# Second layer's bias loads: separate semaphores for column and row biases, with the row loads queued after the first weight

A Trainium2 kernel in raw Bass, reviewed for correctness before it was run.

## The reference

~~~python
import numpy as np
import jax
import jax.numpy as jnp
def _softmax(x, axis=-1):
    return jax.nn.softmax(x, axis=axis)
def _gelu(x):
    return jax.nn.gelu(x, approximate=True)
def _silu(x):
    return jax.nn.silu(x)
def _sigmoid(x):
    return jax.nn.sigmoid(x)
def _layernorm(x, axis=-1, eps=1e-05):
    m = jnp.mean(x, axis=axis, keepdims=True)
    v = jnp.var(x, axis=axis, keepdims=True)
    return (x - m) / jnp.sqrt(v + eps)
def _scatter_add(tgt, idx, src, axis=0):
    return tgt.at[idx].add(src)
def _segment_sum(src, seg, n):
    return jax.ops.segment_sum(src, seg, n)
kernel_name = 'mk_flamingo_gated_d2_seqx_r4_b6da94'
def setup_inputs(seed: int=0):
    np.random.seed(seed)
    _w = jnp.asarray
    def _rec_inputs():
        import jax
        import jax.numpy as jnp
        _rk = jax.random.key(seed)
        x = -0.0005207 + 1.001 * jax.random.normal(jax.random.fold_in(_rk, 1), (4, 512, 512), jnp.float32)
        _lenS = 512 - jax.random.randint(jax.random.fold_in(_rk, 7), (4,), 0, max(1, 512 // 4) + 1, jnp.int32)
        _lenS2 = 512 - jax.random.randint(jax.random.fold_in(_rk, 8), (4,), 0, max(1, 512 // 4) + 1, jnp.int32)
        _ctx_2048P = jax.random.normal(jax.random.fold_in(_rk, 11), (4, 16, 512), jnp.float32)
        _ctx_2048c = jax.random.dirichlet(jax.random.fold_in(_rk, 511), 0.3 * jnp.ones((16,), jnp.float32), (4, 512))
        _ctx_2048t = jnp.einsum('bsk,bkd->bsd', _ctx_2048c, _ctx_2048P)
        _ctx_2048t = _ctx_2048t * jax.lax.rsqrt(jnp.mean(jnp.square(_ctx_2048t)) + 1e-12) * 0.953939
        ctx_2048 = -0.000514642 + 1.00011 * (_ctx_2048t + 0.3 * jax.random.normal(jax.random.fold_in(_rk, 611), (4, 512, 512), jnp.float32))
        _validS = jnp.arange(512)[None, :] < _lenS[:, None]
        _validS2 = jnp.arange(512)[None, :] < _lenS2[:, None]
        _causal = jnp.tril(jnp.ones((512, 512), dtype=bool))
        mask_BxSxS2_ff0 = jnp.where(jnp.ones((4, 512, 512), dtype=bool), 0.0, -1000000000.0).astype(jnp.float32)
        _g = jax.random.normal(jax.random.fold_in(_rk, 9001), (2, 2), jnp.float32)
        _g = jnp.sign(_g) * jnp.maximum(jnp.abs(_g), 1.0) + (_g == 0) * 1.0
        g_xattn = _g[0]
        g_ffn = _g[1]
        return (x, ctx_2048, mask_BxSxS2_ff0, g_xattn, g_ffn)
    x, ctx_2048, mask_BxSxS2_ff0, g_xattn, g_ffn = _rec_inputs()
    def _L0_xattn_setup():
        import jax, jax.numpy as jnp
        import numpy as np
        from math import sqrt
        key = jax.random.key(seed)
        kq, kk, kv = jax.random.split(key, 3)
        B, D, N = (8, 128, 512)
        Q = jax.random.normal(kq, (B, D, N), dtype=jnp.float32)
        K = jax.random.normal(kk, (B, D, N), dtype=jnp.float32)
        V = jax.random.normal(kv, (B, D, N), dtype=jnp.float32)
        return {'Q': Q, 'K': K, 'V': V}
    _L0_xattn_all = _L0_xattn_setup()
    _L0_xattn_in = {k: v for k, v in _L0_xattn_all.items() if k in ()}
    del _L0_xattn_all
    def _L0_ffn_setup():
        import jax, jax.numpy as jnp
        import numpy as np
        B, L, D = (4, 1024, 512)
        DF = 4 * D
        CAPACITY_RATIO = 0.5
        key = jax.random.key(seed)
        ks = jax.random.split(key, 4)
        s = 0.02
        return {'x': jax.random.normal(ks[0], (B, L, D), dtype=jnp.float32), 'w_r': jax.random.normal(ks[1], (D,), dtype=jnp.float32) * s, 'b_r': jnp.zeros((), dtype=jnp.float32), 'w1': jax.random.normal(ks[2], (D, DF), dtype=jnp.float32) * s, 'b1': jnp.zeros((DF,), dtype=jnp.float32), 'w2': jax.random.normal(ks[3], (DF, D), dtype=jnp.float32) * s, 'b2': jnp.zeros((D,), dtype=jnp.float32)}
    _L0_ffn_all = _L0_ffn_setup()
    _L0_ffn_in = {k: v for k, v in _L0_ffn_all.items() if k in ('w_r', 'b_r', 'w1', 'b1', 'w2', 'b2')}
    del _L0_ffn_all
    def _L1_xattn_setup():
        import jax, jax.numpy as jnp
        import numpy as np
        NUM_HEADS = 16
        EPS = 1e-08
        def _dyn_quant(x):
            s = jnp.maximum(jnp.max(jnp.abs(x), axis=-1, keepdims=True) / 127.0, EPS)
            q = jnp.clip(jnp.round(x / s), -127.0, 127.0)
            return (q, s)
        def _quant_weight(w):
            s = jnp.maximum(jnp.max(jnp.abs(w), axis=1, keepdims=True) / 127.0, EPS)
            q = jnp.clip(jnp.round(w / s), -127.0, 127.0)
            return (q, s)
        def _w8a8_linear(x, w, b):
            qx, sx = _dyn_quant(x)
            qw, sw = _quant_weight(w)
            y = jnp.einsum('bnc,oc->bno', qx, qw) * (sx * sw[:, 0])
            return y + b
        key = jax.random.key(seed)
        ks = jax.random.split(key, 9)
        B, N, L, C = (2, 1024, 128, 512)
        sc = 0.02
        return {'x': jax.random.normal(ks[0], (B, N, C), jnp.float32), 'cond': jax.random.normal(ks[1], (B, L, C), jnp.float32), 'mask': jnp.zeros((B, N, L), jnp.float32), 'wq': jax.random.normal(ks[2], (C, C), jnp.float32) * sc, 'bq': jnp.zeros((C,), jnp.float32), 'wk': jax.random.normal(ks[3], (C, C), jnp.float32) * sc, 'bk': jnp.zeros((C,), jnp.float32), 'wv': jax.random.normal(ks[4], (C, C), jnp.float32) * sc, 'bv': jnp.zeros((C,), jnp.float32), 'wo': jax.random.normal(ks[5], (C, C), jnp.float32) * sc, 'bo': jnp.zeros((C,), jnp.float32)}
    _L1_xattn_all = _L1_xattn_setup()
    _L1_xattn_in = {k: v for k, v in _L1_xattn_all.items() if k in ('wq', 'bq', 'wk', 'bk', 'wv', 'bv', 'wo', 'bo')}
    del _L1_xattn_all
    def _L1_ffn_setup():
        import jax, jax.numpy as jnp
        import numpy as np
        D_MODEL = 512
        D_FF = 2048
        def _act_quant(x):
            scale = 127.0 / jnp.clip(jnp.max(jnp.abs(x), axis=-1, keepdims=True), 1e-05)
            xq = jnp.clip(jnp.round(x * scale), -128.0, 127.0) / scale
            return x + jax.lax.stop_gradient(xq - x)
        def _weight_quant(w):
            scale = 1.0 / jnp.clip(jnp.mean(jnp.abs(w)), 1e-05)
            wq = jnp.clip(jnp.round(w * scale), -1.0, 1.0) / scale
            return w + jax.lax.stop_gradient(wq - w)
        def _bitlinear(x, w):
            return jnp.einsum('bsd,fd->bsf', _act_quant(x), _weight_quant(w))
        key = jax.random.key(seed)
        k_x, k_w1, k_w2 = jax.random.split(key, 3)
        x = jax.random.normal(k_x, (4, 1024, D_MODEL), dtype=jnp.float32)
        W1 = jax.random.normal(k_w1, (D_FF, D_MODEL), dtype=jnp.float32) / np.sqrt(D_MODEL)
        W2 = jax.random.normal(k_w2, (D_MODEL, D_FF), dtype=jnp.float32) / np.sqrt(D_FF)
        return {'x': x, 'W1': W1, 'W2': W2}
    _L1_ffn_all = _L1_ffn_setup()
    _L1_ffn_in = {k: v for k, v in _L1_ffn_all.items() if k in ('W1', 'W2')}
    del _L1_ffn_all
    return {'x': x, 'ctx_2048': ctx_2048, 'mask_BxSxS2_ff0': mask_BxSxS2_ff0, 'g_xattn': g_xattn, 'g_ffn': g_ffn, 'L0_ffn_w_r': _L0_ffn_in['w_r'], 'L0_ffn_b_r': _L0_ffn_in['b_r'], 'L0_ffn_w1': _L0_ffn_in['w1'], 'L0_ffn_b1': _L0_ffn_in['b1'], 'L0_ffn_w2': _L0_ffn_in['w2'], 'L0_ffn_b2': _L0_ffn_in['b2'], 'L1_xattn_wq': _L1_xattn_in['wq'], 'L1_xattn_bq': _L1_xattn_in['bq'], 'L1_xattn_wk': _L1_xattn_in['wk'], 'L1_xattn_bk': _L1_xattn_in['bk'], 'L1_xattn_wv': _L1_xattn_in['wv'], 'L1_xattn_bv': _L1_xattn_in['bv'], 'L1_xattn_wo': _L1_xattn_in['wo'], 'L1_xattn_bo': _L1_xattn_in['bo'], 'L1_ffn_W1': _L1_ffn_in['W1'], 'L1_ffn_W2': _L1_ffn_in['W2']}
def reference(x, ctx_2048, mask_BxSxS2_ff0, g_xattn, g_ffn, L0_ffn_w_r, L0_ffn_b_r, L0_ffn_w1, L0_ffn_b1, L0_ffn_w2, L0_ffn_b2, L1_xattn_wq, L1_xattn_bq, L1_xattn_wk, L1_xattn_bk, L1_xattn_wv, L1_xattn_bv, L1_xattn_wo, L1_xattn_bo, L1_ffn_W1, L1_ffn_W2):
    import jax
    import jax.numpy as jnp
    def _L0_xattn_ref(Q, K, V):
        import jax, jax.numpy as jnp
        import numpy as np
        from math import sqrt
        dk = Q.shape[1]
        x = jnp.einsum('bdn,bdm->bnm', Q, K) / sqrt(dk)
        score = jax.nn.sigmoid(x)
        out = jnp.einsum('bvn,bnm->bvm', V, score)
        return out
    def _L0_ffn_ref(x, w_r, b_r, w1, b1, w2, b2):
        import jax, jax.numpy as jnp
        import numpy as np
        B, L, D = (4, 1024, 512)
        DF = 4 * D
        CAPACITY_RATIO = 0.5
        b, l, d = x.shape
        k = int(l * CAPACITY_RATIO)
        scores = jnp.einsum('bld,d->bl', x, w_r) + b_r
        _, idx = jax.lax.top_k(scores, k)
        x_sel = jnp.take_along_axis(x, idx[:, :, None], axis=1)
        h = jax.nn.gelu(jnp.einsum('bkd,df->bkf', x_sel, w1) + b1)
        out_sel = jnp.einsum('bkf,fd->bkd', h, w2) + b2
        batch_ix = jnp.arange(b)[:, None]
        out = jnp.zeros_like(x).at[batch_ix, idx].set(out_sel)
        return out
    def _L1_xattn_ref(x, cond, mask, wq, bq, wk, bk, wv, bv, wo, bo):
        import jax, jax.numpy as jnp
        import numpy as np
        NUM_HEADS = 16
        EPS = 1e-08
        def _dyn_quant(x):
            s = jnp.maximum(jnp.max(jnp.abs(x), axis=-1, keepdims=True) / 127.0, EPS)
            q = jnp.clip(jnp.round(x / s), -127.0, 127.0)
            return (q, s)
        def _quant_weight(w):
            s = jnp.maximum(jnp.max(jnp.abs(w), axis=1, keepdims=True) / 127.0, EPS)
            q = jnp.clip(jnp.round(w / s), -127.0, 127.0)
            return (q, s)
        def _w8a8_linear(x, w, b):
            qx, sx = _dyn_quant(x)
            qw, sw = _quant_weight(w)
            y = jnp.einsum('bnc,oc->bno', qx, qw) * (sx * sw[:, 0])
            return y + b
        B, N, C = x.shape
        L = cond.shape[1]
        H = NUM_HEADS
        D = C // H
        inv_sqrt_d = np.float32(1.0 / np.sqrt(D))
        q = _w8a8_linear(x, wq, bq).reshape(B, N, H, D).transpose(0, 2, 1, 3)
        k = (cond @ wk.T + bk).reshape(B, L, H, D).transpose(0, 2, 1, 3)
        v = (cond @ wv.T + bv).reshape(B, L, H, D).transpose(0, 2, 1, 3)
        scores = jnp.einsum('bhnd,bhld->bhnl', q, k) * inv_sqrt_d + mask[:, None]
        attn = jax.nn.softmax(scores, axis=-1)
        o = jnp.einsum('bhnl,bhld->bhnd', attn, v)
        o = o.transpose(0, 2, 1, 3).reshape(B, N, C)
        return _w8a8_linear(o, wo, bo)
    def _L1_ffn_ref(x, W1, W2):
        import jax, jax.numpy as jnp
        import numpy as np
        D_MODEL = 512
        D_FF = 2048
        def _act_quant(x):
            scale = 127.0 / jnp.clip(jnp.max(jnp.abs(x), axis=-1, keepdims=True), 1e-05)
            xq = jnp.clip(jnp.round(x * scale), -128.0, 127.0) / scale
            return x + jax.lax.stop_gradient(xq - x)
        def _weight_quant(w):
            scale = 1.0 / jnp.clip(jnp.mean(jnp.abs(w)), 1e-05)
            wq = jnp.clip(jnp.round(w * scale), -1.0, 1.0) / scale
            return w + jax.lax.stop_gradient(wq - w)
        def _bitlinear(x, w):
            return jnp.einsum('bsd,fd->bsf', _act_quant(x), _weight_quant(w))
        h = jax.nn.silu(_bitlinear(x, W1))
        return _bitlinear(h, W2)
    x = x + jnp.tanh(g_xattn[0]) * _L0_xattn_ref(_layernorm(x, axis=-1), ctx_2048, ctx_2048)
    x = x + jnp.tanh(g_ffn[0]) * _L0_ffn_ref(_layernorm(x, axis=-1), L0_ffn_w_r, L0_ffn_b_r, L0_ffn_w1, L0_ffn_b1, L0_ffn_w2, L0_ffn_b2)
    x = x + jnp.tanh(g_xattn[1]) * _L1_xattn_ref(_layernorm(x, axis=-1), ctx_2048, mask_BxSxS2_ff0, L1_xattn_wq, L1_xattn_bq, L1_xattn_wk, L1_xattn_bk, L1_xattn_wv, L1_xattn_bv, L1_xattn_wo, L1_xattn_bo)
    x = x + jnp.tanh(g_ffn[1]) * _L1_ffn_ref(_layernorm(x, axis=-1), L1_ffn_W1, L1_ffn_W2)
    return x
_drawn_inputs = setup_inputs
def setup_inputs(seed=0):
    import zlib
    import numpy as np
    out = dict(_drawn_inputs(seed))
    spreads = {'g_ffn': (-1.0, 0.6),
     'L0_ffn_b1': (0.0, 0.8),
     'L0_ffn_b2': (0.0, 0.8),
     'L1_xattn_bq': (0.0, 0.8),
     'L1_xattn_bk': (0.0, 2.0),
     'L1_xattn_bv': (0.0, 0.8),
     'L1_xattn_bo': (0.0, 0.754)}
    factors = {'L0_ffn_w_r': 5.246,
     'L0_ffn_w1': 4.133,
     'L0_ffn_w2': 3.842,
     'L1_xattn_wq': 8.0,
     'L1_xattn_wk': 8.0,
     'L1_xattn_wv': 5.131,
     'L1_xattn_wo': 4.603,
     'L1_ffn_W1': 2.846,
     'L1_ffn_W2': 2.733}
    for name, (base, spread) in spreads.items():
        noise = np.random.default_rng([zlib.crc32(name.encode()), seed]).standard_normal(out[name].shape)
        drawn = base * np.exp(spread * noise) if base else spread * noise
        out[name] = jnp.asarray(drawn.astype(out[name].dtype))
    for name, factor in factors.items():
        out[name] = (out[name] * factor).astype(out[name].dtype)
    return out
~~~

## The kernel before

This version passed the check below.

Parts that the change does not touch are left out, as marked.

~~~python
from contextlib import ExitStack
import concourse.bass as bass
from concourse import mybir
F32 = mybir.dt.float32
BF16 = mybir.dt.bfloat16
I32 = mybir.dt.int32
F32R = mybir.dt.float32r
FP8 = mybir.dt.float8e4
ALU = mybir.AluOpType
ACT = mybir.ActivationFunctionType
AX = mybir.AxisListType
P = 128
LN_EPS = 1e-5
W8_EPS = 1e-8
BIT_EPS = 1e-5
QMAX = 127.0
ROUND = 1.5 * 2.0 ** 23
RSQRT_SEED = 0x5F3759DF
NEWTON_STEPS = 3
LOWEST = 3.0e38
def rows(ap, b):
    return ap[b].rearrange("(t p) c -> p t c", p=P)
# ... lines 23 to 52 left out
def gated_decoder(
    nc: bass.Bass, x, ctx_in, mask, g_xattn, g_ffn, w_r, b_r, w1, b1, w2, b2,
    wq, bq, wk, bk, wv, bv, wo, bo, bw1, bw2, x_mid, out,
):
    with ExitStack() as ctx:
        sh = Shared()
        C = x.shape[2]
        def sb(name, shape, dt=F32):
            return ctx.enter_context(nc.sbuf_tensor(name, shape, dt))
# ... lines 62 to 68 left out
        sh.psum = [ctx.enter_context(nc.psum_tensor(f"psum{i}", [P, 512], F32)) for i in range(8)]
        sh.psum_b = [t[:, :].bitcast(BF16) for t in sh.psum]
        sh.x2_stored = ctx.enter_context(nc.semaphore("x2_stored"))
        sh.front = nc.sbuf_base
        layer0(nc, sh, x, ctx_in, g_xattn, g_ffn, w_r, b_r, w1, b1, w2, b2, wq, wk, wv, wo, x_mid)
        layer1(nc, sh, x_mid, ctx_in, mask, bq, bk, bv, bo, bw1, bw2, out)
def layer0(nc, sh, x, ctx_in, g_xattn, g_ffn, w_r, b_r, w1, b1, w2, b2, wq, wk, wv, wo, x_mid):
    B, S, C = x.shape
    DF = w1.shape[1]
    T = S // P
    CT_ = C // P
    FT = DF // P
    PAIRS = FT // 2
    KEEP = S // 2
    JT = KEEP // P
    SIG_SCALE = float(S) ** -0.5
# ... lines 85 to 87 left out
    with ExitStack() as ctx:
        def sb(name, shape, dt=F32):
            return ctx.enter_context(nc.sbuf_tensor(name, shape, dt))
# ... lines 91 to 95 left out
        def sem(name):
            return ctx.enter_context(nc.semaphore(name))
        K = 1024
# ... lines 99 to 141 left out
        RING = 8
# ... lines 143 to 196 left out
        LN_LINKS = 2 * T + 3 + 3 * NEWTON_STEPS
        CHAIN_A = LN_LINKS
        CHAIN_B = LN_LINKS + 3 * T
        with nc.Block() as block:
# ... lines 201 to 256 left out
            def _(act):
                act.dma_start(gates[:, 0:2], g_xattn.partition_broadcast(P)).then_inc(gates_loaded, 16)
                act.dma_start(gates[:, 2:4], g_ffn.partition_broadcast(P)).then_inc(gates_loaded, 16)
                act.dma_start(w_r_row[:, :], w_r.partition_broadcast(P)).then_inc(consts_loaded, 16)
                act.dma_start(b_r_col[:, :], b_r.partition_broadcast(P)).then_inc(consts_loaded, 16)
                act.dma_start(b2_row[:, :], b2.partition_broadcast(P)).then_inc(consts_loaded, 16)
                act.dma_start(b1_col[:, :], b1.rearrange("(f p) -> p f", p=P),
                              allow_slow_non_contiguous=True).then_inc(consts_loaded, 16)
                def context_highs(b):
                    act.wait_ge(c_loaded, b * 16 + 16)
# ... lines 267 to 293 left out
                with act.Fori(0, B - 1) as b:
                    cross_attend(b, True)
                cross_attend(B - 1, False)
                def spread_scores(b, bank):
# ... lines 298 to 334 left out
                with act.Fori(0, B - 1) as b:
                    feed_forward(b, True)
                feed_forward(B - 1, False)
            @block.tensor
            def _(pe):
# ... lines 340 to 376 left out
                with pe.Fori(0, B - 1) as b:
                    cross_attend(b, True)
                cross_attend(B - 1, False)
                def gather(b, banks):
# ... lines 381 to 444 left out
                with pe.Fori(0, B - 1) as b:
                    feed_forward(b, True)
                feed_forward(B - 1, False)
            @block.vector
            def _(dve):
# ... lines 450 to 522 left out
                def whole_weights():
                    link = Link(dve, chain_w, 0, 0)
                    dve.wait_ge(xsel_psum, 4 * B)
                    for i in range(2):
                        w = w_in[1 + i]
                        dve.wait_ge(w_loaded[1 + i], 16)
                        link(dve.tensor_reduce(sh.w_amax[:, i, :], w[:, :, :], AX.X, ALU.max, apply_absolute_value=True))
                        link(dve.tensor_scalar(sh.w_scale[:, i, :], sh.w_amax[:, i, :], 1.0 / QMAX, W8_EPS,
                                               ALU.mult, ALU.max))
# ... lines 532 to 566 left out
                with dve.Fori(0, B - 1) as b:
                    cross_attend(b, True)
                cross_attend(B - 1, False)
                gathered_highs(0, psum[0:4])
                residual(B - 1)
                with dve.Fori(0, B - 1) as b:
                    feed_forward(b, True)
                feed_forward(B - 1, False)
def layer1(nc, sh, x_mid, ctx_in, mask, bq, bk, bv, bo, bw1, bw2, out):
    B, S, C = x_mid.shape
    DF = bw1.shape[0]
    T = S // P
    CT_ = C // P
    FT = DF // P
    FQ = DF // 512
    HEADS = 16
    HD = C // HEADS
    HPG = P // HD
    GROUPS = HEADS // HPG
    UNITS = GROUPS * HPG * T
    Q_SCALE = float(HD) ** -0.5
    ident, ident_b, ones, psum, psum_b = sh.ident, sh.ident_b, sh.ones, sh.psum, sh.psum_b
    gate_x1, gate_f1 = sh.gates[:, 1:2], sh.gates[:, 3:4]
    with ExitStack() as ctx:
        def sb(name, shape, dt=F32):
            return ctx.enter_context(nc.sbuf_tensor(name, shape, dt))
# ... lines 593 to 597 left out
        def sem(name):
            return ctx.enter_context(nc.semaphore(name))
        K = 1024
# ... lines 601 to 608 left out
        xres_at = region("xres_at", 8 * K)
        bv_row = sb("bv_row", [P, C])
        bo_row = sb("bo_row", [P, C])
        bq_col = sb("bq_col", [P, CT_])
        bk_col = sb("bk_col", [P, CT_])
# ... lines 614 to 632 left out
        mv = sb("mv2", [P, T, 2])
        var = sb("var2", [P, T])
        rstd = sb("rstd2", [P, T])
        nr_a = sb("nr_a2", [P, T])
        nr_b = sb("nr_b2", [P, T])
        rstd_q = sb("rstd_q", [P, T])
        shift_q = sb("shift_q", [P, T])
        scale_q = sb("scale_q", [P, T])
        inv_q = sb("inv_q", [P, T])
        held = sb("held", [P, 16])
        amax = sb("amax", [P, T])
        scale = sb("scale", [P, T])
        inv = sb("inv", [P, T])
        gscale = sb("gscale", [P, T])
        h_unit = sb("h_unit", [P, T])
        h_amax = sb("h_amax", [P, T])
        h_part = sb("h_part", [P, FQ])
        h_inv = sb("h_inv", [P, T])
        h_scale = sb("h_scale", [P, T])
        qxT = sb("qxT", [P, CT_, S], BF16)
        vv = sb("vv", [P, T, C])
        neg_max = sb("neg_max", [P, UNITS])
        prob_sum = sb("prob_sum", [P, T, HEADS])
        prob_inv = sb("prob_inv", [P, T, HEADS])
        probs_at = region("probs_at", 8 * K)
        probs = at("probs", [P, 4, S], F32, probs_at)
        k4 = at("k4", [P, HEADS, S], F32R, k4_at)
        q4 = at("q4", [P, HEADS, S], F32R, q4_at)
        probsT = at("probsT", [P, 2, HPG, T, 2 * P], F32, arena)
        c_in0 = at("c_in20", [P, T, C], F32, arena + 16 * K)
        c_in = at("c_in2", [P, T, C], F32, x_at)
        ctxT = at("ctxT2", [P, CT_, S], F32, arena + 24 * K)
        k_hi = at("k_hi", [P, CT_, S], F32R, arena)
        k_lo = at("k_lo", [P, CT_, S], F32R, arena + 8 * K)
        q_hi0 = at("q_hi0", [P, CT_, S], F32R, arena)
        q_lo0 = at("q_lo0", [P, CT_, S], F32R, arena + 8 * K)
        q_hi = at("q_hi", [P, CT_, S], F32R, probs_at)
        q_lo = at("q_lo", [P, CT_, S], F32R, m_at)
        xnq = at("xnq", [P, T, C], F32, q4_at)
        qxq = at("qxq", [P, T, C], BF16, q4_at + 8 * K)
        qxqT = at("qxqT", [P, CT_, S], BF16, q4_at + 12 * K)
        hact = at("hact", [P, 2, DF], F32, arena)
        hq = at("hq", [P, 2, DF], BF16, arena + 16 * K)
        hqT = at("hqT", [P, 2, FT, P], BF16, arena + 24 * K)
        wv_in, wq_in, wo_in, wk_in = [at(f"w_in2{i}", [P, CT_, C], F32, q4_at + 8 * K * i) for i in range(4)]
        w_whole = at("w_whole2", [P, 2, CT_, C], BF16, q4_at + 40 * K)
        BWC = FT * C // 4
        bw_in = [at("bw_in0", [P, 4, BWC], F32, k4_at), at("bw_in1", [P, 4, BWC], F32, q4_at)]
        bw_whole = [at(f"bw_whole{k}", [P, BWC], BF16, (xres_at, probs_at)[k // 2] + 4 * K * (k % 2)) for k in range(4)]
        magnitudes = [at(f"magnitudes{k}", [P, BWC], BF16, m_at + 4 * K * k) for k in range(2)]
        biases_loaded = sem("biases_loaded")
        bq_ready = sem("bq_ready")
        chain1 = sem("chain1")
        linear_psum = sem("linear_psum")
        linear_act_ready = sem("linear_act_ready")
        linear_dve_ready = sem("linear_dve_ready")
        bw_loaded = [[sem(f"bw{i + 1}_loaded_{k}") for k in range(4)] for i in range(2)]
        magnitude_ready = sem("magnitude_ready")
        last_magnitude_ready = sem("last_magnitude_ready")
        bw_sum_psum = sem("bw_sum_psum")
        bw_inv_ready = sem("bw_inv_ready")
        bw_rounding = sem("bw_rounding")
        bw_whole_ready = sem("bw_whole_ready")
        bwT_psum = sem("bwT_psum")
        bwT_ready = [sem("bwT_ready_even"), sem("bwT_ready_odd")]
        x_loaded = sem("x_loaded2")
        c_loaded = sem("c_loaded2")
        m_loaded = sem("m_loaded")
        chain2 = sem("chain2")
        ctxT_psum = sem("ctxT_psum2")
        ctxT_ready = sem("ctxT_ready2")
        k_psum = sem("k_psum")
        k_hi_ready = sem("k_hi_ready")
        k_lo_ready = sem("k_lo_ready")
        k_stacked = sem("k_stacked")
        v_psum = sem("v_psum")
        v_ready = sem("v_ready")
        qx_ready = sem("qx_ready")
        sx_ready = sem("sx_ready")
        sxrow_psum = sem("sxrow_psum")
        sxrow_ready = sem("sxrow_ready")
        qxT_psum = sem("qxT_psum")
        qxT_ready = sem("qxT_ready")
        q_psum = sem("q_psum")
        q_scaled = sem("q_scaled")
        q_hi_ready = sem("q_hi_ready")
        q_lo_ready = sem("q_lo_ready")
        q_stacked = [sem("q_stacked_0"), sem("q_stacked_1")]
        x_used = sem("x_used")
        rstd_q_ready = sem("rstd_q_ready")
        xnq_ready = sem("xnq_ready")
        inv_q_ready = sem("inv_q_ready")
        xnq_rounding = sem("xnq_rounding")
        qxq_ready = sem("qxq_ready")
        out_scaled = sem("out_scaled")
        x3_ready = sem("x3_ready")
        score_psum = sem("score_psum2")
        masked_ready = sem("masked_ready")
        probs_ready = sem("probs_ready")
        pT_psum = sem("pT_psum")
        pT_ready = [sem("pT_ready_even"), sem("pT_ready_odd")]
# ... lines 734 to 749 left out
        LAG = 3
        SCORE_BANKS, TURN_BANKS = 3, 3
        HALF = 2 * P
        HG = 2 * GROUPS
        UH = UNITS // HG
        STACKS = HPG * 4
        STEPS = UNITS + LAG + UH + 3
        CONTEXT_BANKS = (0, 1, 2, 4)
# ... lines 758 to 765 left out
        LN_LINKS = 2 * T + 3 + 3 * NEWTON_STEPS
        FIRST_LINKS = LN_LINKS + T + 3 + T
        Q_LINKS = LN_LINKS + 2
        CHAIN2 = Q_LINKS + HG + 3 + T + 1 + LN_LINKS + T + 4 + T + 5 * T + FQ - 2
        def layer_norm(dve, link, src):
            layer_norm_stats(dve, link, src, stats)
            layer_norm_root(dve, link, stats, mv, var, rstd, nr_a, nr_b)
        def bwT_bank(i, n):
            return psum_b[n % 3][:, :].rearrange("p (a b) -> p a b", a=(2, 8)[i])
        def bwT_half(i, n):
            k, half = divmod(n, 2)
            if i == 0:
                return bw1T[:, 2 * half:2 * half + 2, 512 * k:512 * (k + 1)]
            return bw2T[:, 8 * half:8 * half + 8, P * k:P * (k + 1)]
        with nc.Block() as block:
            @block.gpsimd
            def _(pool):
                def batch(b, more):
                    for t in range(T):
                        pool.wait_ge(out_scaled, b * T + t + 1)
                        pool.tensor_tensor(xres[:, t, :], xres[:, t, :], xn[:, t, :], ALU.add).then_inc(x3_ready, 1)
                    if more:
                        pool.wait_ge(xnq_rounding, b * T + T)
                        pool.tensor_tensor(held[:, 12:13], ones[:, 0:1], ones[:, 0:1], ALU.add)
                        for t in range(T):
                            pool.tensor_scalar(qxq[:, t, :], xnq[:, t, :], -ROUND, None, ALU.add).then_inc(qxq_ready, 1)
                with pool.Fori(0, B - 1) as b:
                    batch(b, True)
                batch(B - 1, False)
            @block.sync
            def _(sp):
                def load_context(b, c_in):
                    sp.dma_start(c_in[:, :, :], rows(ctx_in, b)).then_inc(c_loaded, 16)
                def stack_keys(b):
                    sp.wait_ge(k_hi_ready, b * CT_ + CT_)
                    sp.wait_ge(k_lo_ready, b * CT_ + CT_)
                    for g, part in enumerate((k_hi, k_lo, k_hi, k_lo)):
                        for r in range(HPG):
                            sp.dma_start(k4[HD * g:HD * (g + 1), r::HPG, :].bitcast(F32),
                                         part[HD * r:HD * (r + 1), :, :].bitcast(F32)).then_inc(k_stacked, 16)
                def stack_queries(b, q_hi, q_lo):
                    for half in range(2):
                        sp.wait_ge(q_hi_ready, b * CT_ + 2 * half + 2)
                        sp.wait_ge(q_lo_ready, b * CT_ + 2 * half + 2)
                        for g, part in enumerate((q_hi, q_hi, q_lo, q_lo)):
                            for r in range(HPG):
                                heads = slice(2 * half * HPG + r, 2 * (half + 1) * HPG, HPG)
                                sp.dma_start(q4[HD * g:HD * (g + 1), heads, :].bitcast(F32),
                                             part[HD * r:HD * (r + 1), 2 * half:2 * half + 2, :].bitcast(F32)
                                             ).then_inc(q_stacked[half], 16)
                load_context(0, c_in0)
                sp.dma_start(x_in[:, :, :], rows(x_mid, 0)).then_inc(x_loaded, 16)
                sp.dma_start(bv_row[:, :], bv.partition_broadcast(P)).then_inc(biases_loaded, 16)
                sp.dma_start(bo_row[:, :], bo.partition_broadcast(P)).then_inc(biases_loaded, 16)
                sp.dma_start(bq_col[:, :], bq.rearrange("(c p) -> p c", p=P),
                             allow_slow_non_contiguous=True).then_inc(biases_loaded, 16)
                sp.dma_start(bk_col[:, :], bk.rearrange("(c p) -> p c", p=P),
                             allow_slow_non_contiguous=True).then_inc(biases_loaded, 16)
                for k in range(4):
                    sp.dma_start(bw_in[0][:, k, :].rearrange("p (t c) -> p t c", t=FT // 4),
                                 bw1[BWC // C * P * k:BWC // C * P * (k + 1), :].rearrange("(t p) c -> p t c", p=P)
                                 ).then_inc(bw_loaded[0][k], 16)
                sp.wait_ge(linear_psum, 4 * CT_)
                for k in range(4):
                    sp.dma_start(bw_in[1][:, k, :], bw2[P * k:P * (k + 1), :]).then_inc(bw_loaded[1][k], 16)
                sp.wait_ge(sh.x2_stored, 16 * B)
                sp.wait_ge(magnitude_ready, 7)
                sp.dma_start(m_in[:, :, :], rows(mask, 0)).then_inc(m_loaded, 16)
                sp.wait_ge(bw_whole_ready, 4)
                stack_keys(0)
                sp.wait_ge(bw_whole_ready, 8)
                stack_queries(0, q_hi0, q_lo0)
                with sp.Fori(0, B - 1) as b:
                    sp.wait_ge(x_used, b * T + T)
                    load_context(b + 1, c_in)
                    sp.wait_ge(ctxT_psum, (b + 2) * CT_)
                    sp.dma_start(x_in[:, :, :], rows(x_mid, b + 1)).then_inc(x_loaded, 16)
                    stack_keys(b + 1)
                    stack_queries(b + 1, q_hi, q_lo)
                    for half in range(2):
                        sp.wait_ge(q_stacked[half], (b + 2) * 16 * STACKS)
                    sp.dma_start(m_in[:, :, :], rows(mask, b + 1)).then_inc(m_loaded, 16)
                    sp.wait_ge(x_done, b * T + T + 1)
                    sp.dma_start(rows(out, b), xres[:, :, :]).then_inc(out_stored, 16)
                sp.wait_ge(x_done, B * T + 1)
                sp.dma_start(rows(out, B - 1), xres[:, :, :]).then_inc(out_stored, 16)
                sp.wait_ge(out_stored, 16 * B + 1)
            @block.scalar
            def _(act):
                for c in range(CT_):
                    act.wait_ge(linear_psum, c + 1)
                    act.copy(wqT[:, c, :], psum_b[c][:, 0:C]).then_inc(linear_act_ready, 1)
                for c in range(CT_):
                    act.wait_ge(linear_psum, 2 * CT_ + c + 1)
                    act.copy(wkT[:, c, :], psum[c][:, :]).then_inc(linear_act_ready, 1)
                act.wait_ge(linear_psum, 4 * CT_ + 1)
                act.copy(swo_row[:, :], psum[0][:, :]).then_inc(linear_act_ready, 1)
                def magnitude(i, k):
                    n = 4 * i + k
                    act.wait_ge(bw_loaded[i][k], 16)
                    if n >= 2:
                        act.wait_ge(magnitude_ready, n - 1)
                    act.activation(magnitudes[n % 2][:, :], bw_in[i][:, k, :], ACT.Abs,
                                   accum_out=bw_part[:, i, k:k + 1]).then_inc(magnitude_ready, 1)
                def round_chunk(i, k):
                    act.wait_ge(bw_inv_ready, i + 1)
                    act.activation(bw_in[i][:, k, :], bw_in[i][:, k, :], ACT.Identity, scale=bw_inv[:, i:i + 1],
                                   bias=round_col[:, 0:1]).then_inc(bw_rounding, 1)
                def turned_bw(i):
                    for n in range(1, 8, 2):
                        act.wait_ge(bwT_psum, 8 * i + n + 1)
                        act.activation(bwT_half(i, n), bwT_bank(i, n), ACT.Sign, saturate=False).then_inc(bwT_ready[1], 1)
                def turned_context(b):
# ... lines 879 to 927 left out
                            if u >= 4:
                                act.wait_ge(pT_psum, b * UNITS + u - 3)
                            act.activation(probs[:, u % 4, :], psum[u % SCORE_BANKS][:, :], ACT.Exp, scale=-1.0,
                                           bias=neg_max[:, u:u + 1],
                                           accum_out=prob_sum[:, nt, h:h + 1]).then_inc(probs_ready, 1)
                        hg = past_half_group(s, 1)
                        if hg is not None:
                            act.wait_ge(av_psum, b * HG + hg + 1)
                            act.copy(attnT[:, hg % 2, :], psum[6 + hg % 2][:, 0:HALF]).then_inc(av_ready, 1)
                def hidden(b, t):
                    for f in range(FQ):
                        act.wait_ge(h_psum, (b * T + t) * FQ + f + 1)
                        if t >= 2 and f == 0:
                            act.wait_ge(hq_ready, b * T + t - 1)
                        act.activation(hact[:, t % 2, 512 * f:512 * f + 512], psum[2 + f][:, :], ACT.Silu,
                                       scale=h_unit[:, t:t + 1]).then_inc(h_ready, 1)
                def round_hidden(b, t):
                    act.wait_ge(h_inv_ready, b + 1)
                    act.activation(hact[:, t % 2, :], hact[:, t % 2, :], ACT.Identity, scale=h_inv[:, t:t + 1],
                                   bias=round_col[:, 0:1]).then_inc(h_rounding, 1)
                def hidden_turned(b, t, banks):
                    for i in banks:
                        act.wait_ge(hqT_psum, (b * T + t) * 2 + i + 1)
                        act.copy(hqT[:, t % 2, 8 * i:8 * i + 8, :], psum_b[i][:, :]).then_inc(hqT_act_ready, 1)
                def batch(b, more):
                    attend(b, more)
                    if more:
                        key_highs(b + 1, range(2))
                    turned_rows(3 * b + 1)
                    if more:
                        normed_queries(b)
                        key_highs(b + 1, range(2, CT_))
                        rounded_queries(b)
                        query_scales(b + 1)
                        turned_rows(3 * b + 2, qxqT)
                        turned_rows(3 * b + 3)
                        query_highs(b + 1, q_hi)
                        act.wait_ge(k_stacked, (b + 2) * 16 * STACKS)
                    else:
                        turned_rows(3 * b + 2)
                    hidden(b, 0)
                    hidden(b, 1)
                    hidden(b, 2)
                    hidden_turned(b, 0, range(2))
                    hidden(b, 3)
                    hidden_turned(b, 1, range(2))
                    round_hidden(b, 2)
                    hidden_turned(b, 2, range(1))
                    hidden_turned(b, 3, range(1))
                turned_context(0)
                act.wait_ge(biases_loaded, 64)
                act.mul(bq_col[:, :], bq_col[:, :], Q_SCALE).then_inc(bq_ready, 1)
                for c in range(CT_):
                    magnitude(0, c)
                    key_highs(0, (c,))
                query_scales(0)
                turned_rows(0)
                round_chunk(0, 1)
                round_chunk(0, 3)
                for k in range(3):
                    magnitude(1, k)
                turned_bw(0)
                act.wait_ge(bq_ready, 1)
                round_chunk(1, 1)
                round_chunk(1, 3)
                act.wait_ge(k_stacked, 16 * STACKS)
                query_highs(0, q_hi0)
                turned_bw(1)
                with act.Fori(0, B - 1) as b:
                    batch(b, True)
                batch(B - 1, False)
            @block.tensor
            def _(pe):
                for i in range(2):
                    for c in range(CT_):
                        for t in range(CT_):
                            mm = pe.transpose(psum_b[4 * i + c][:, t * P:(t + 1) * P], w_whole[:, i, t, c * P:(c + 1) * P],
                                              ident_b[:, :])
                        mm.then_inc(linear_psum, 1)
                for i, (w, ready) in enumerate(((wk_in, linear_act_ready), (wv_in, linear_dve_ready))):
                    for c in range(CT_):
                        pe.wait_ge(ready, c + 1)
                        for t in range(CT_):
                            mm = pe.transpose(psum[4 * i + c][:, t * P:(t + 1) * P], w[:, t, c * P:(c + 1) * P], ident[:, :])
                        mm.then_inc(linear_psum, 1)
                pe.wait_ge(linear_act_ready, CT_ + 1)
                for t in range(CT_):
                    mm = pe.transpose(psum[0][:, t * P:(t + 1) * P], sh.w_scale[:, 1, t:t + 1].to_broadcast([P, P]), ident[:, :])
                mm.then_inc(linear_psum, 1)
                def bw_sums(i):
                    pe.wait_ge(magnitude_ready, 4 * i + (4, 3)[i])
                    if i:
                        pe.wait_ge(last_magnitude_ready, 1)
                    pe.matmul(psum[3][:, 0:4], ones[:, :], bw_part[:, i, :], start=True, stop=True).then_inc(bw_sum_psum, 1)
                def turn_bw(i):
                    for n in range(8):
                        k, half = divmod(n, 2)
                        if half == 0:
                            pe.wait_ge(bw_whole_ready, 4 * i + k + 1)
                        if n >= 3:
                            pe.wait_ge(bwT_ready[(n - 3) % 2], 4 * i + (n - 3) // 2 + 1)
# ... lines 1029 to 1077 left out
                def score(b, u):
                    hg, r, nt = unit(u)
                    h = (hg // 2) * HPG + r
                    pe.matmul(psum[u % SCORE_BANKS][:, :], q4[:, h, nt * P:(nt + 1) * P], k4[:, h, :],
                              start=True, stop=True).then_inc(score_psum, 1)
                def first_scores(b):
                    pe.wait_ge(k_stacked, b * 16 * STACKS + 16 * STACKS)
# ... lines 1085 to 1130 left out
                def hold(bank):
                    pe.matmul(bank[:, 0:1], ident_b[:, :], ident_b[:, 0:1], start=True, stop=True)
                def up(b, t, more=False):
                    for f in range(FQ):
# ... lines 1135 to 1235 left out
                with pe.Fori(0, B - 1) as b:
                    batch(b, True)
                batch(B - 1, False)
            @block.vector
            def _(dve):
# ... lines 1241 to 1253 left out
                def last_magnitude():
                    dve.wait_ge(bw_loaded[1][3], 16)
                    dve.tensor_reduce(bw_part[:, 1, 3:4], bw_in[1][:, 3, :], AX.X, ALU.add,
                                      apply_absolute_value=True).then_inc(last_magnitude_ready, 1)
                def bw_unit(i):
                    link = setup_link
# ... lines 1260 to 1296 left out
                def w8_scales(link):
                    link(dve.tensor_reduce(amax[:, :], xn[:, :, :], AX.X, ALU.max, apply_absolute_value=True))
                    link(dve.tensor_scalar(scale[:, :], amax[:, :], 1.0 / QMAX, W8_EPS, ALU.mult, ALU.max))
                    link(dve.reciprocal(inv[:, :], scale[:, :]))
# ... lines 1301 to 1305 left out
                def biased_values(b, tiles):
                    for t in tiles:
                        dve.wait_ge(v_psum, b * T + t + 1)
                        dve.tensor_tensor(vv[:, t, :], psum[4 + t][:, :], bv_row[:, :], ALU.add).then_inc(v_ready, 1)
                def query_rows(b, link):
                    dve.wait_ge(x_loaded, b * 16 + 16)
# ... lines 1312 to 1320 left out
                def query_scales(b, link):
                    dve.wait_ge(xnq_ready, b * T + T)
                    link(dve.tensor_reduce(amax[:, :], xnq[:, :, :], AX.X, ALU.max, apply_absolute_value=True))
                    link(dve.tensor_scalar(scale_q[:, :], amax[:, :], 1.0 / QMAX, W8_EPS, ALU.mult, ALU.max))
                    dve.reciprocal(inv_q[:, :], scale_q[:, :]).then_inc(inv_q_ready, 1)
# ... lines 1326 to 1350 left out
                def attend(b, link):
                    for s in range(STEPS):
                        if SCORE_BANKS <= s < UNITS:
                            mask_score(b, s)
                        if 8 <= s < 8 + T:
                            t = s - 8
                            dve.wait_ge(out_stored, b * 16 + 1)
                            dve.scalar_tensor_tensor(xres[:, t, :], bo_row[:, :], gate_x1, x_in[:, t, :],
                                                     ALU.mult, ALU.add).then_inc(x_used, 1)
                        u = s - LAG
# ... lines 1361 to 1386 left out
                def hidden_scales(b, t, link):
                    if t == 0:
                        for f in range(FQ):
                            dve.wait_ge(h_ready, b * T * FQ + f + 1)
                            dve.tensor_reduce(h_part[:, f:f + 1], hact[:, 0, 512 * f:512 * f + 512], AX.X, ALU.max,
                                              apply_absolute_value=True).then_inc(link.sem, 1)
                            link.count += 1
                        link.wait()
                        link(dve.tensor_reduce(h_amax[:, 0:1], h_part[:, :], AX.X, ALU.max))
                    else:
                        dve.wait_ge(h_ready, (b * T + t + 1) * FQ)
                        link(dve.tensor_reduce(h_amax[:, t:t + 1], hact[:, t % 2, :], AX.X, ALU.max,
                                               apply_absolute_value=True))
                    link(dve.tensor_scalar(h_scale[:, t:t + 1], h_amax[:, t:t + 1], BIT_EPS, 1.0 / QMAX,
                                           ALU.max, ALU.mult))
# ... lines 1402 to 1424 left out
                def batch(b, more):
# ... lines 1426 to 1443 left out
                        dve.scalar_tensor_tensor(xn[:, t, :], psum[(2, 3, 0, 1)[t]][:, :], gscale[:, t:t + 1], swo_row[:, :],
                                                 ALU.mult, ALU.mult).then_inc(out_scaled, 1)
                        if not more and t >= 2:
                            residual_stats(t - 2)
                    if more:
                        query_scales(b, link)
                        key_lows(b + 1, range(2, 3))
                    for t in range(0 if more else T - 2, T):
                        residual_stats(t)
                    if more:
                        key_lows(b + 1, range(3, 4))
                    layer_norm_root(dve, link, stats, mv, var, rstd, nr_a, nr_b)
                    for t in range(T):
                        dve.tensor_scalar(xn[:, t, :], xres[:, t, :], mv[:, t, 0:1], rstd[:, t:t + 1],
                                          ALU.subtract, ALU.mult).then_inc(link.sem, 1)
                        link.count += 1
                    if more:
                        biased_values(b + 1, range(2))
                    link.wait()
                    link(dve.tensor_reduce(amax[:, :], xn[:, :, :], AX.X, ALU.max, apply_absolute_value=True))
                    link(dve.tensor_scalar(scale[:, :], amax[:, :], BIT_EPS, 1.0 / QMAX, ALU.max, ALU.mult))
                    link(dve.reciprocal(inv[:, :], scale[:, :]))
                    link(dve.tensor_scalar(h_unit[:, :], scale[:, :], bw_mean[:, 0:1], None, ALU.mult))
                    quantize(link)
                    if more:
                        biased_values(b + 1, range(2, T))
                        scaled_queries(b + 1, psum[4:8])
                        query_lows(b + 1, q_hi, q_lo)
                        dve.wait_ge(k_stacked, (b + 2) * 16 * STACKS)
                    for t in range(2):
                        hidden_scales(b, t, link)
                        round_hidden(t, link)
                        whole_hidden(b, t, link)
                    hidden_scales(b, 2, link)
                    hidden_scales(b, 3, link)
                    residual(b, 0)
                    round_hidden(3, link)
                    whole_hidden(b, 2, link)
                    whole_hidden(b, 3, link)
                    hidden_turned(b, 2)
                    residual(b, 1)
                    hidden_turned(b, 3)
                    residual(b, 2)
                    if more:
                        mask_first_scores(b + 1)
                    residual(b, 3)
                    assert link.count == FIRST_LINKS + CHAIN2 - (0 if more else Q_LINKS), link.count
                link = Link(dve, chain2, CHAIN2, 0)
                query_rows(0, link)
                assert link.count == FIRST_LINKS
                dve.wait_ge(biases_loaded, 64)
                key_lows(0, range(CT_))
                bw_unit(0)
                whole_chunks(0)
                last_magnitude()
                scaled_queries(0, [psum[bank] for bank in (2, 7, 5, 6)])
                biased_values(0, range(1))
                bw_unit(1)
                turned_bw(0)
                whole_chunks(1)
                query_lows(0, q_hi0, q_lo0)
                biased_values(0, range(1, T))
                turned_bw(1)
                mask_first_scores(0)
                with dve.Fori(0, B - 1) as b:
                    batch(b, True)
                batch(B - 1, False)
_INS = ['x', 'ctx_2048', 'mask_BxSxS2_ff0', 'g_xattn', 'g_ffn', 'L0_ffn_w_r', 'L0_ffn_b_r', 'L0_ffn_w1', 'L0_ffn_b1',
        'L0_ffn_w2', 'L0_ffn_b2', 'L1_xattn_wq', 'L1_xattn_bq', 'L1_xattn_wk', 'L1_xattn_bk', 'L1_xattn_wv',
        'L1_xattn_bv', 'L1_xattn_wo', 'L1_xattn_bo', 'L1_ffn_W1', 'L1_ffn_W2']
def kernel(**inputs):
    import numpy as _np
    import concourse.bacc as _bacc
    from concourse import mybir as _mybir
    from concourse.bass_utils import run_bass_kernel_spmd as _run
    nc = _bacc.Bacc("TRN2", target_bir_lowering=False, num_devices=1)
    arrays, args = {}, []
    for name in _INS:
        a = _np.ascontiguousarray(inputs[name])
        a = a.reshape(a.shape or (1,))
        arrays[f"in_{name}_dram"] = a
        args.append(nc.dram_tensor(f"in_{name}_dram", a.shape, _mybir.dt.from_np(a.dtype), kind="ExternalInput").ap())
    shape = tuple(inputs['x'].shape)
    x_mid = nc.dram_tensor("x_mid_dram", shape, _mybir.dt.float32, kind="Internal").ap()
    out = nc.dram_tensor("out_0_dram", shape, _mybir.dt.float32, kind="ExternalOutput").ap()
    gated_decoder(nc, *args, x_mid, out)
    r = _run(nc, [arrays], core_ids=[0])
    return r.results[0]["out_0_dram"]
~~~

## The change

The setup of the second layer needs the small per-partition biases `bq_col` and `bk_col` early, and the broadcast rows `bv_row` and `bo_row` only later. The change gives the two pairs separate semaphores and moves the row loads behind the four chunks of the first feed-forward weight. ScalarE and VectorE then wait only for the columns before the key work. VectorE waits for the rows just before the first biased values, so the weight chunks and the key path start sooner.

~~~diff
--- before.py
+++ after.py
@@ -679,9 +679,10 @@
         BWC = FT * C // 4
         bw_in = [at("bw_in0", [P, 4, BWC], F32, k4_at), at("bw_in1", [P, 4, BWC], F32, q4_at)]
         bw_whole = [at(f"bw_whole{k}", [P, BWC], BF16, (xres_at, probs_at)[k // 2] + 4 * K * (k % 2)) for k in range(4)]
         magnitudes = [at(f"magnitudes{k}", [P, BWC], BF16, m_at + 4 * K * k) for k in range(2)]
-        biases_loaded = sem("biases_loaded")
+        bias_cols_loaded = sem("bias_cols_loaded")
+        bias_rows_loaded = sem("bias_rows_loaded")
         bq_ready = sem("bq_ready")
         chain1 = sem("chain1")
         linear_psum = sem("linear_psum")
         linear_act_ready = sem("linear_act_ready")
@@ -814,18 +815,18 @@
                                              part[HD * r:HD * (r + 1), 2 * half:2 * half + 2, :].bitcast(F32)
                                              ).then_inc(q_stacked[half], 16)
                 load_context(0, c_in0)
                 sp.dma_start(x_in[:, :, :], rows(x_mid, 0)).then_inc(x_loaded, 16)
-                sp.dma_start(bv_row[:, :], bv.partition_broadcast(P)).then_inc(biases_loaded, 16)
-                sp.dma_start(bo_row[:, :], bo.partition_broadcast(P)).then_inc(biases_loaded, 16)
                 sp.dma_start(bq_col[:, :], bq.rearrange("(c p) -> p c", p=P),
-                             allow_slow_non_contiguous=True).then_inc(biases_loaded, 16)
+                             allow_slow_non_contiguous=True).then_inc(bias_cols_loaded, 16)
                 sp.dma_start(bk_col[:, :], bk.rearrange("(c p) -> p c", p=P),
-                             allow_slow_non_contiguous=True).then_inc(biases_loaded, 16)
+                             allow_slow_non_contiguous=True).then_inc(bias_cols_loaded, 16)
                 for k in range(4):
                     sp.dma_start(bw_in[0][:, k, :].rearrange("p (t c) -> p t c", t=FT // 4),
                                  bw1[BWC // C * P * k:BWC // C * P * (k + 1), :].rearrange("(t p) c -> p t c", p=P)
                                  ).then_inc(bw_loaded[0][k], 16)
+                sp.dma_start(bv_row[:, :], bv.partition_broadcast(P)).then_inc(bias_rows_loaded, 16)
+                sp.dma_start(bo_row[:, :], bo.partition_broadcast(P)).then_inc(bias_rows_loaded, 16)
                 sp.wait_ge(linear_psum, 4 * CT_)
                 for k in range(4):
                     sp.dma_start(bw_in[1][:, k, :], bw2[P * k:P * (k + 1), :]).then_inc(bw_loaded[1][k], 16)
                 sp.wait_ge(sh.x2_stored, 16 * B)
@@ -974,9 +975,9 @@
                     round_hidden(b, 2)
                     hidden_turned(b, 2, range(1))
                     hidden_turned(b, 3, range(1))
                 turned_context(0)
-                act.wait_ge(biases_loaded, 64)
+                act.wait_ge(bias_cols_loaded, 32)
                 act.mul(bq_col[:, :], bq_col[:, :], Q_SCALE).then_inc(bq_ready, 1)
                 for c in range(CT_):
                     magnitude(0, c)
                     key_highs(0, (c,))
@@ -1490,14 +1491,15 @@
                     assert link.count == FIRST_LINKS + CHAIN2 - (0 if more else Q_LINKS), link.count
                 link = Link(dve, chain2, CHAIN2, 0)
                 query_rows(0, link)
                 assert link.count == FIRST_LINKS
-                dve.wait_ge(biases_loaded, 64)
+                dve.wait_ge(bias_cols_loaded, 32)
                 key_lows(0, range(CT_))
                 bw_unit(0)
                 whole_chunks(0)
                 last_magnitude()
                 scaled_queries(0, [psum[bank] for bank in (2, 7, 5, 6)])
+                dve.wait_ge(bias_rows_loaded, 32)
                 biased_values(0, range(1))
                 bw_unit(1)
                 turned_bw(0)
                 whole_chunks(1)
~~~

## The check

The check is the build for the chip, then a run in the instruction-level simulator with its race detector on. The run must end, and the outputs must be finite and agree with the reference within bounds. The ways it can end:

A. it passes
B. a data race: two accesses to the same memory (SBUF, PSUM or DRAM) that nothing orders, a PSUM bank conflict among them
C. a semaphore race: a wait that different increments can meet, or an increment or clear that is not ordered with a wait and can change what the wait sees
D. deadlock or hang: instructions wait on each other for ever, whether the build finds the cycle, the simulator stops, or the run times out
E. NaN or inf turns up in an output or on the way
F. wrong values: finite, but they differ from the reference by more than the check allows
G. a read of memory that was never written or still holds another tile's data, or an access out of bounds
H. the build refuses the kernel: no space, an operand or instruction that the hardware rules do not allow, or a check of the builder such as low-precision accumulation
I. the chip stops the program with an error

## The review, before the run

**Semaphore counts.** `bias_cols_loaded` gets two increments of 16, from the `bq_col` and `bk_col` DMAs. `bias_rows_loaded` gets two of 16, from `bv_row` and `bo_row`. All four DMAs sit outside any loop. Every wait is for 32, the full sum of its semaphore. The Trainium skill's page "DMA: Bandwidth & Descriptors" says DMAs finish engine by engine, so that only a complete count proves the data landed. With two DMAs on one semaphore, 32 cannot be met while either is partly in flight. No wait asks for 16 of a shared semaphore, and none keeps the old 64, which would hang.

**`bq_col`.** SP writes it. ScalarE rescales it in place with `act.mul(bq_col[:, :], bq_col[:, :], Q_SCALE)` after `act.wait_ge(bias_cols_loaded, 32)`. ScalarE still waits for `bq_ready` before `query_highs(0, q_hi0)`. This order is unchanged. A VectorE read of it in `query_lows` would follow the high parts, as before.

**`bk_col`.** The key parts on ScalarE (`key_highs`) and VectorE (`key_lows(0, range(CT_))`) are its consumers. Each engine waits for the columns ahead of them, so both 16s are in.

**`bv_row`.** The visible reader is `biased_values`, through `dve.tensor_tensor(vv[:, t, :], psum[4 + t][:, :], bv_row[:, :], ALU.add)`. Its first call is `biased_values(0, range(1))`, directly after the new `dve.wait_ge(bias_rows_loaded, 32)`. Later calls are on the same engine, later in program order.

**`bo_row`.** It is read in `attend` by `dve.scalar_tensor_tensor(xres[:, t, :], bo_row[:, :], gate_x1, ...)`, inside `batch`. That comes after all setup, so the same wait covers it in every trip. Neither row is written again.

**VectorE work between the two waits.** `key_lows`, `bw_unit(0)`, `whole_chunks(0)`, `last_magnitude` and `scaled_queries` now run before the rows are known to be present. The first three and `last_magnitude` handle keys and the feed-forward weights. `scaled_queries` scales query PSUM, and the value and output biases have no part in that. Its body is in an omitted stretch, so it is the place that deserves the least trust. A query step that reads `bv_row` or `bo_row` would not match the reference's arithmetic.

**Other engines.** GpSimd's whole program is shown and reads no bias. The visible ScalarE code uses no row bias, so dropping its wait for the rows exposes nothing there. TensorE's visible operands are weights, queries, keys, scales, `bw_part`, `ones` and the identities.

**Deadlock.** SP issues context, `x_in`, the two columns, four `bw_in[0]` chunks and the two rows, with no wait in between. The first wait after them is `sp.wait_ge(linear_psum, 4 * CT_)`, as before. That count comes from transposes that need none of these loads. The rows therefore always get issued, and VectorE's new wait must end.

**Buffer reuse.** `bv_row` and `bo_row` have their own `sb` allocations rather than places in a shared `region`, so a later load overwrites no live data. `bw_in[0]` at `k4_at` had no wait in front of it before either. It is first overwritten as `k4` by `stack_keys(0)`, still behind `sp.wait_ge(bw_whole_ready, 4)`. The waits for `x_loaded`, `c_loaded` and `bw_loaded` are separate and untouched, so no reader relied on the old bias wait for them.

**PSUM.** ScalarE and VectorE may start key work earlier, but bank handovers depend on `k_psum`, `v_psum`, `bw_sum_psum` and their kin, which do not change.

**Build.** One more semaphore is allocated. The layer lists roughly 75, far from the 256 of the hardware even with the first layer's added. A leftover use of the name `biases_loaded` would stop the build. Both waits that are visible were replaced, and each consuming engine needed only one. Shapes, access patterns and `allow_slow_non_contiguous=True` are as before.

**Numerics.** No arithmetic changes.

Chances: A 94%, B 2%, C 1%, D 1%, E 0.3%, F 0.5%, G 0.5%, H 0.6%, I 0.1%.

Forecast: A

## The result

The version passed the check.

## Which parts matter

Each of these was run through the same check:

- the change without its part at lines 828 to 828 (from `sp.wait_ge(linear_psum, 4 * CT_)`) of the kernel before: deadlocked ("DeadlockException: Deadlock detected! / simulate(): machine quiescent with 25 timeline(s) still parked — deadlock: /   core 0 I-2108: parked on SemWait { wait: SyncWait { sync_type: semaphore, id: 203, ant_name: Some("out_scaled"), wait_mode: sem_ge_reg, wait_value: None, wait_reg: Some("Pool_tmp_2105") }, receive_overhead_ns: 35 }")

## Why

The change moves four loads between two semaphores and moves two of the loads later. It holds because each wait asks for everything its semaphore can receive, every visible reader comes after the right wait, and the moved loads are always issued.

**Counts.** `bias_cols_loaded` gets 16 from the `bq_col` load and 16 from the `bk_col` load. `bias_rows_loaded` gets 16 from `bv_row` and 16 from `bo_row`. The four loads stand outside every loop, and all three visible waits ask for 32.

The Trainium skill, in "DMA: Bandwidth & Descriptors", states that the engines of a DMA raise its semaphore separately. A wait for 16 on a semaphore with two loads in flight could therefore pass with neither load complete. The full 32 cannot. A wait left at 64 could never be met, because each semaphore ends at 32. Neither slip was run.

**The rows on VectorE.** The first visible reader of `bv_row` is `biased_values(0, range(1))`. It stands directly after `dve.wait_ge(bias_rows_loaded, 32)`. `bo_row` is read in `attend` by `dve.scalar_tensor_tensor(xres[:, t, :], bo_row[:, :], gate_x1, x_in[:, t, :],`. That is inside the batches, after all of setup on the same engine, so one wait serves every trip. Without this wait VectorE would have no wait on the row loads' own semaphore before the value add. That was not run.

**The loads must be issued.** The run with a part left out bears on this. The part in front of `sp.wait_ge(linear_psum, 4 * CT_)` is the pair of row loads in their new place. The change has already taken them out of their old place, so without the part no row load exists, `bias_rows_loaded` stays at 0, and the run deadlocked.

In code order, VectorE's waiter is `dve.wait_ge(bias_rows_loaded, 32)`, in its setup before any batch. The increments it needs belong to the missing SP loads. VectorE's batches, with `.then_inc(out_scaled, 1)`, come later in its program. GpSimd has no setup and first waits at `pool.wait_ge(out_scaled, b * T + t + 1)`.

GpSimd therefore waits for VectorE, and VectorE waits for loads that are not in the program. The tool message names the GpSimd wait, which is a consequence rather than the origin. That step is read from the code: only one of the 25 parked timelines is printed.

**No cycle through SP.** In the passing version SP has no wait between the context load and the row loads. The first wait after them is the one on `linear_psum`. The loads thus depend on nothing that VectorE does in this block.

Placed after `sp.wait_ge(bw_whole_ready, 8)`, they could have closed a circle, since `whole_chunks(1)` follows the row wait on VectorE. The body of `whole_chunks` is not printed, and this was not run.

**The columns.** ScalarE waits for 32 before `act.mul(bq_col[:, :], bq_col[:, :], Q_SCALE)`. VectorE waits for 32 before `key_lows(0, range(CT_))`. The passing run, with the race detector on, found no fault in this order. Arithmetic and operands did not change.

**Not settled.** No run removed a wait singly, so it is not shown which of the two column waits is needed. VectorE's may be covered by other semaphores, since the body of `key_lows` is left out. No timing is shown, so whether setup became shorter is open.

## On a chip

The simulator pass does not show whether the new order saves time on a chip. "DMA: Bandwidth & Descriptors" says that all issued loads share the same 16 DMA engines and that only the complete count of a semaphore proves the data landed. The waits for 32 meet that rule, but no chip run is shown.

## The review in hindsight

The forecast of A was right. The deciding steps were the count of two increments of 16 against each wait for 32, and the Deadlock paragraph: "The rows therefore always get issued, and VectorE's new wait must end." The run without the row loads shows that this condition carries the change, because the same wait then never ends.

The check of readers between the two waits was also sound, and it marked `scaled_queries` as the place read with least certainty.

One claim had too little under it: "The layer lists roughly 75, far from the 256 of the hardware even with the first layer's added." The first layer's semaphores were never counted. The deadlock message gives `out_scaled` the id 203, and more semaphores are declared after it. How ids are handed out is not shown, but "far" was not earned. The build accepted the extra semaphore, so the conclusion stands.

It is also loose to say that `bw_in[0]` is "first overwritten as `k4`": `round_chunk` writes its chunks in place before that. This changes nothing in the forecast.

## What to carry to other kernels

When one DMA semaphore for loads that are issued once, with no wait between them, is split in two, add up the increments of each new semaphore and check that every wait asks for exactly that sum. Then list each buffer's readers behind the matching wait. When a load is moved later, check that it is still issued and that no wait ahead of it in its queue depends on its consumer: with the moved loads missing, the kernel here deadlocked. The parked wait that a tool prints may be far downstream, so follow it back through program order to a wait that has no producer, or to a cycle of waits.
